# A change to a kernel

A Trainium2 kernel in raw Bass. Each change is traced through the code before it is run; then its result is given, and at the end why.

## The inputs

The reference program's inputs, by name, type and shape:

~~~text
L0_attn_x: float32 [2, 1024, 256]
L0_attn_norm_w: float32 [256]
L0_attn_norm_b: float32 [256]
L0_attn_x_proj_w: float32 [256, 256]
L0_attn_dt_proj_w: float32 [256, 128]
L0_attn_dt_proj_b: float32 [256]
L0_attn_A_log: float32 [256, 64]
L0_attn_D_param: float32 [256]
L0_attn_out_proj_w: float32 [256, 256]
L0_ffn_gate_w: float32 [64, 256]
L0_ffn_gate_bias: float32 [64]
L0_ffn_w_up_shared: float32 [256, 512]
L0_ffn_w_down_shared: float32 [512, 256]
L0_ffn_w1_experts: float32 [64, 256, 128]
L0_ffn_w2_experts: float32 [64, 128, 256]
~~~

## The kernel

This version passes the check below. Parts that the changes do not touch are left out, as marked.

~~~python
import numpy as np
import concourse.bass as bass
from concourse import mybir
from contextlib import ExitStack
P = 128
T = 2048
NBATCH = 2
L = T // NBATCH
D = 256
N = 64
RANK = 128
PERIOD = 64
EXPERTS, TOPK, GROUPS, TOPG = 64, 6, 8, 4
INTER, SHARED = 128, 512
SCALE = 2.5
EPS = 1e-5
BIG = 1e30
TT = T // P
BLK = 8
CH = D // BLK
PAIRS = CH // 2
SL = NBATCH * PAIRS
GRP = 8
NFILL = 4
PRE = 1
NPRE = PRE * SL
LATE = (BLK - 1) * SL + 3
MPI = 15
MBUF = 3
NPAIR = MPI * (BLK - 1 - PRE)
NMT = 2 * NPAIR
NXT = NMT + 4
DLEAD, GLEAD = 3, 3
assert LATE == (BLK - 1) * SL + GLEAD and NMT >= (T * TOPK + EXPERTS * (P - 1)) // P
PARTS = 3
PLOAD = 16 * (2 * PARTS + 1)
RING = 12
def state_space_and_experts(nc, x, xprojT, dtT, vecs, A_l, outT, gateT, gbias, w_up, w_down, w_exp, out):
    f32, bf16 = mybir.dt.float32, mybir.dt.bfloat16
    i32, u32 = mybir.dt.int32, mybir.dt.uint32
    ALU, ACT, AX = mybir.AluOpType, mybir.ActivationFunctionType, mybir.AxisListType
    ctx = ExitStack()
    with ctx:
        def sb(name, shape, dt=f32):
            return ctx.enter_context(nc.sbuf_tensor(name, shape, dt))
        def sem(name):
            return ctx.enter_context(nc.semaphore(name))
        parts_d = nc.dram_tensor("parts_d", (2, PARTS, D + CH, T), bf16, kind="Internal").ap()
        xg_d = nc.dram_tensor("xg_d", (NXT * P, D), f32, kind="Internal").ap()
        xs_d = nc.dram_tensor("xs_d", (T, D), f32, kind="Internal").ap()
        yg_d = nc.dram_tensor("yg_d", (NMT * P, D), f32, kind="Internal").ap()
        ys_d = nc.dram_tensor("ys_d", (D, NBATCH, L), f32, kind="Internal").ap()
        map_d = nc.dram_tensor("map_d", (2 * P, 1), u32, kind="Internal").ap()
        X = sb("X", [P, TT, D])
        AD = X[:, :, :].rearrange("p (a b) d -> p a (b d)", a=4)
        XN = sb("XN", [P, TT, D])
        xnT = sb("xnT", [P, 2, T])
        vec = sb("vec", [P, 2, 4])
        wn = sb("wn", [P, TT, TOPK])
        slot = sb("slot", [P, TOPK, TT], i32)
        emap = sb("emap", [1, 2 * P], u32)
# ... lines 62 to 65 left out
        CB = sb("CB", [P, NBATCH, PERIOD, 32])
        H = sb("H", [P, 2 * GRP, L])
        U = sb("U", [P, 4, L])
        GS = sb("GS", [P, 2, L])
        PD = sb("PD", [PARTS * CH, NBATCH, L], bf16)
        PG = sb("PG", [PARTS * CH, NBATCH, L], bf16)
        sel = sb("sel", [PARTS * CH, PAIRS, P], bf16)
        YS = sb("YS", [P, 2, 512])
        XG = sb("XG", [P, MBUF, 2, D])
        WE = sb("WE", [P, MBUF, 2, 2 * INTER + D])
        W1 = WE[:, :, :, 0:2 * INTER].rearrange("p a u (k i) -> p a u k i", k=2)
        W2 = WE[:, :, :, 2 * INTER:]
        XT = sb("XT", [P, 2, 2, P])
        RL = sb("RL", [P, 2, P])
        AS = sb("AS", [P, 2, P])
        YO = sb("YO", [P, MBUF, 2, D])
        ps = ctx.enter_context(nc.psum_tensor("ps", [P, 8, 512], f32))
        xn2T = H[:, 0:4, :].rearrange("p (h b) t -> p h (b t)", h=2)
        dpre = H[:, 4:6, :].rearrange("p b t -> p (b t)")
# ... lines 85 to 87 left out
        z_t = H[:, 7, :]
        e_t = H[:, 8, :]
        l_t = H[:, 9, :]
        u_t = H[:, 10, :]
        dtg = H[:, 11:13, :]
        res = H[:, 13:15, :]
        prt = H[:, 15, :].bitcast(bf16).rearrange("p (a t) -> p a t", a=2)
        XN2 = H[:, 8:12, :].rearrange("p a (b c) -> p (a b) c", c=D)
        prt3 = GS[:, :, :].rearrange("p a t -> p (a t)").bitcast(bf16).rearrange("p (a t) -> p a t", a=4)
# ... lines 97 to 99 left out
               XG[:, 1, :, :].rearrange("p u d -> p (u d)")]
        shared_out = [RL[:, :, :].rearrange("p u t -> p (u t)"), AS[:, :, :].rearrange("p u t -> p (u t)")]
        wo = GS[:, 0, 0:512].rearrange("p (k m) -> p k m", k=2)
        sc = H[:, 0, :]
        scb = H[:, 1, :]
        ra = H[:, 2, :]
        rb = H[:, 3, :]
        OH = H[:, 4:10, :]
        msel = H[:, 10, :]
        pos = H[:, 11, :]
        tot = H[:, 12, :]
        rc = H[:, 13, :]
        tri = H[:, 14, 0:64]
        iota_e = H[:, 14, 64:128]
        bias_b = H[:, 14, 128:192]
        small = H[:, 14, 192:1024]
        mbf = H[:, 15, 0:512].bitcast(bf16)
        ltri = H[:, 15, 512:576].bitcast(bf16)
        onesb = H[:, 15, 576:640].bitcast(bf16)
        st6 = sb("st6", [P, TT, 6])
        mv = sb("mv", [P, TT, 2])
        rstd = sb("rstd", [P, TT])
        rtmp = sb("rtmp", [P, 2, TT])
        x_in = sem("x_in")
        w_in = sem("w_in")
        w2_in = sem("w2_in")
# ... lines 126 to 131 left out
        sh_ready = sem("sh_ready")
        xs_stored = sem("xs_stored")
        zeros_stored = sem("zeros_stored")
        zero_set = sem("zero_set")
        consts = sem("consts")
# ... lines 137 to 140 left out
        job_done = sem("job_done")
# ... lines 142 to 144 left out
        act_evac = sem("act_evac")
        dve_evac = sem("dve_evac")
        proj_mm = sem("proj_mm")
        a_exp = sem("a_exp")
        z_ready = sem("z_ready")
        e_ready = sem("e_ready")
        l_ready = sem("l_ready")
        dt_ready_p = sem("dt_ready_p")
        part1_ready = sem("part1_ready")
        part2_ready = sem("part2_ready")
        split_ready = sem("split_ready")
        parts_stored = sem("parts_stored")
        oh_ready = sem("oh_ready")
        prefix_mm = sem("prefix_mm")
        map_ready = sem("map_ready")
        map_stored = sem("map_stored")
        map_loaded = sem("map_loaded")
# ... lines 162 to 200 left out
        def row(n):
            return WE[:, n % RING // 4, n % 4 // 2, n % 2 * D:(n % 2 + 1) * D]
        def at_least_0(value):
            return max(value, 0) if isinstance(value, int) else value
        def vector_tile(i):
            return i < NPRE or i >= LATE or i % 2 == 1
        def by_vector(it, c):
            if isinstance(it, int):
                return sum(vector_tile(i) for i in range(it * SL + c))
            return NPRE + (it - PRE) * (SL // 2) + c // 2
        def by_gpsimd(it, c):
            if isinstance(it, int):
                return it * SL + c - by_vector(it, c)
            return (it - PRE) * (SL // 2) + (c + 1) // 2
        def on_gpsimd(it, c):
            return not vector_tile(it * SL + c) if isinstance(it, int) else c % 2 == 0
        def two_g(it, c):
            return isinstance(it, int) and (it * SL + c < NPRE or it * SL + c >= LATE)
        def g_bank(it, c):
            return 2 + 2 * (it * SL + c) % 4 if two_g(it, c) else 2
        block = ctx.enter_context(nc.Block())
        JOBS = ([("xnT", q, "act") for q in range(8)] + [("xn2T", q, "dve") for q in range(8)]
                + [("logit", q, "act") for q in range(2)] + [("B", q, "dve") for q in range(4)]
                + [("dpre", q, "act") for q in range(4)] + [("dt", q, "dve") for q in range(8)]
                + [("C", q, "dve") for q in range(2)]
                + [("prefix", q, "dve") for q in range(4)])
        JN = {(k, q): n for n, (k, q, _) in enumerate(JOBS)}
        def job_bank(n):
            return n % 8 if n < 32 else 2 + (n - 32) % 6
        assert JN["dpre", 3] == 25 and JN["dt", 7] == 33
        STORED = [0, 6, 12, 24]
        def evac_no(n):
            return sum(1 for _, _, c in JOBS[:n + 1] if c == JOBS[n][2])
        @block.sync
        def _(sp):
            xv = x.rearrange("(k p) d -> p k d", p=P)
            for c in range(4):
                sp.dma_start(X[:, 4 * c:4 * c + 4, :], xv[:, 4 * c:4 * c + 4, :]).then_inc(x_in, 16)
            sp.dma_start(vec[:, :, :], vecs).then_inc(w_in, 16)
            sp.dma_start(Wgate, gateT).then_inc(w_in, 16)
            sp.dma_start(Wproj, xprojT).then_inc(w_in, 16)
            sp.dma_start(Wdt, dtT).then_inc(w_in, 16)
            sp.dma_start(Aneg[:, 0:P], A_l).then_inc(w_in, 16)
            sp.dma_start(wup, w_up.rearrange("(k p) m -> p k m", p=P)).then_inc(wsh_in, 16)
            sp.dma_start(wdn, w_down.rearrange("(k p) m -> p k m", p=P)).then_inc(wsh_in, 16)
            sp.wait_ge(zero_set, 1)
            zr = xg_d.rearrange("(a p) d -> p a d", p=P)
            for c in range(0, NXT, 8):
                n = min(8, NXT - c)
                sp.dma_start(zr[:, c:c + n, :], CB[:, :, :, :].rearrange("p b r m -> p (b r m)")[:, 0:n * D].rearrange("p (a d) -> p a d", d=D))\
                    .then_inc(zeros_stored, 16)
            for q in range(4):
                h, b = q // 2, q % 2
                for kind in range(2):
                    sp.wait_ge(split_ready, 2 * q + kind + 1)
                    for a in range(PARTS):
                        src = (prt[:, kind, :] if a == 2 else prt3[:, 2 * kind + a, :])
                        sp.dma_start(parts_d[kind, a, h * P:(h + 1) * P, b * L:(b + 1) * L], src)\
                            .then_inc(parts_stored, 16)
                        if h == 1:
                            sp.dma_start(parts_d[kind, a, D:D + CH, b * L:(b + 1) * L], src[0:CH, :])\
                                .then_inc(parts_stored, 16)
            sp.wait_ge(parts_stored, 16 * (24 + 12))
            def load_parts(block_no, b):
                sp.dma_start(Acur[:, b, :], Aneg[:, bass.ds(block_no * PAIRS, PAIRS)]).then_inc(s_parts[b], 16)
                for kind, dst in ((0, PD), (1, PG)):
                    for a in range(PARTS):
                        sp.dma_start(dst[a * CH:(a + 1) * CH, b, :],
                                     parts_d[kind, a, bass.ds(block_no * CH, CH), b * L:(b + 1) * L])\
                            .then_inc(s_parts[b], 16)
            sp.wait_ge(aneg_ready, 2)
            load_parts(0, 0)
            sp.dma_start(bias_b, gbias.partition_broadcast(P)).then_inc(w2_in, 16)
            sp.wait_ge(sh_ready, TT)
            sp.dma_start(xs_d.rearrange("(k p) d -> p k d", p=P), X[:, :, :]).then_inc(xs_stored, 16)
            sp.wait_ge(map_ready, 1)
            for c in range(2):
                sp.dma_start(map_d[c * P:(c + 1) * P, :],
                             small[:, 820 + c:821 + c].bitcast(u32)).then_inc(map_stored, 16)
            sp.wait_ge(map_stored, 32)
            sp.dma_start(emap[:, :], map_d.rearrange("a b -> b a")).then_inc(map_loaded, 16)
            sp.wait_ge(map_loaded, 16)
            def load_expert(m, par):
                sp.dma_start(XG[:, par, :, :],
                             xg_d[bass.ds(m * 2 * P, 2 * P), :].rearrange("(u p) d -> p u d", p=P))\
                    .then_inc(s_mx[par], 16)
                for u in range(2):
                    e = sp.value_load(emap[0:1, bass.ds(m * 2 + u, 1)], min_val=0, max_val=EXPERTS - 1)
                    sp.dma_start(WE[:, par, u, :],
                                 w_exp[bass.ds(e, 1)].rearrange("e p n -> (e p) n")).then_inc(s_mx[par], 16)
            def store_fill(F, blk, s, f):
                G = F // NFILL if isinstance(F, int) else None
                par = f % 2
                sp.wait_ge(y_evac, F + 1)
                b, half = (s // PAIRS), (s // GRP) % 2
                for d2 in range(2):
                    dst = ys_d.rearrange("(k w g q) b (f j x) -> k w b f q j g x", k=BLK, w=2, q=2, f=NFILL, j=4)
                    dst = dst[bass.ds(blk, 1), half, b, f, d2].rearrange("k j g x -> (k j) g x")
                    src = YS[d2:96 + d2 + 1:32, par, :].rearrange("j (g x) -> j g x", g=GRP)
                    sp.dma_start(dst, src).then_inc(s_ys[par], 16)
            def body(it, moe):
                for s in range(SL):
# ... lines 303 to 310 left out
                    if s % 2 == 1:
                        f = (s % GRP) // 2
                        F = (it * 4 + s // GRP - 1) * NFILL + f
# ... lines 314 to 321 left out
            for it in range(PRE):
                body(it, False)
            sp.wait_ge(scattered, 16 * TT * TOPK)
            for m in range(MBUF - 1):
                load_expert(m, m)
            with sp.Fori(PRE, BLK - 1) as it:
                body(it, True)
            sp.dma_start(XN[:, :, :], xs_d.rearrange("(k p) d -> p k d", p=P)).then_inc(x_again, 16)
            sp.wait_ge(gs_ready, by_gpsimd(BLK, 0))
            sp.wait_ge(u_pool, by_gpsimd(BLK, 0) + 2)
# ... lines 332 to 353 left out
        def _(pool):
            nc.gpsimd.memset(CB[:, :, :, :], 0.0).then_inc(zero_set, 1)
            nc.gpsimd.memset(ident[:, :], 0.0).then_inc(pchain, 1)
            nc.gpsimd.memset(sel[:, :, :], 0.0).then_inc(pchain, 1)
            pool.wait_ge(pchain, 1)
            nc.gpsimd.affine_select(out=ident[:, :], in_=ident[:, :], compare_op=ALU.not_equal, fill=1.0,
                                    base=0, pattern=[[-1, P]], channel_multiplier=1).then_inc(consts, 1)
            pool.wait_ge(pchain, 2)
            for a in range(PARTS):
                pool.wait_ge(consts, a + 1)
                v = sel[a * CH:(a + 1) * CH, :, :].rearrange("p j (h n) -> p j h n", h=2)
                nc.gpsimd.affine_select(out=v, in_=v, compare_op=ALU.not_equal, fill=1.0, base=0,
                                        pattern=[[-2, PAIRS], [-1, 2], [0, N]], channel_multiplier=1)\
                    .then_inc(consts, 1)
            pool.wait_ge(consts, 4)
            pool.wait_ge(parts_stored, 16 * (24 + 12))
            pool.wait_ge(dt_ready_p, 8)
            nc.gpsimd.memset(tri, 1.0).then_inc(pchain, 1)
            nc.gpsimd.memset(ltri, 1.0).then_inc(pchain, 1)
            nc.gpsimd.memset(onesb, 1.0).then_inc(consts, 1)
            nc.gpsimd.memset(U[:, 0, 0:1], 0.0).then_inc(u_pool, 2)
            nc.gpsimd.memset(U[:, 0, 1:2], 0.0).then_inc(moe_L2, 1)
# ... lines 376 to 378 left out
            nc.gpsimd.iota(iota_e, pattern=[[1, EXPERTS]], base=0, channel_multiplier=0,
                           allow_small_or_imprecise_dtypes=True).then_inc(consts, 1)
            nc.gpsimd.iota(small[:, 800:802], pattern=[[P, 2]], base=0, channel_multiplier=1,
                           allow_small_or_imprecise_dtypes=True).then_inc(consts, 1)
            pool.wait_ge(pchain, 4)
            tv = tri.rearrange("p (g h) -> p g h", g=GROUPS)
            nc.gpsimd.affine_select(out=tv, in_=tv, compare_op=ALU.is_gt, fill=0.0, base=0,
                                    pattern=[[1, GROUPS], [-1, GROUPS]], channel_multiplier=0)\
                .then_inc(consts, 1)
            nc.gpsimd.affine_select(out=ltri, in_=ltri, compare_op=ALU.is_gt, fill=0.0, base=0,
                                    pattern=[[1, P]], channel_multiplier=-1).then_inc(consts, 1)
            def scatter(k, t):
                pool.indirect_dma_start(xg_d, bass.IndirectOffsetOnAxis(ap=slot[:, k, t:t + 1].bitcast(u32), axis=0),
                                        XN[:, t, :], None).then_inc(scattered, 16)
            def body(it):
                for s in range(SL):
                    c = s + GLEAD - 1
                    if on_gpsimd(it, c):
                        pool.wait_ge(gs_ready, by_gpsimd(it, c) + 1)
                        pool.wait_ge(scan_done, it * SL + c - 3)
                        b = c // PAIRS % NBATCH
                        nc.gpsimd.tensor_tensor(U[:, c % 4, :], GS[:, c // 2 % 2, :], B2[:, b * L:(b + 1) * L],
                                                ALU.mult).then_inc(u_pool, 1)
            for t in range(TT):
                pool.wait_ge(sh_copied, t + 1)
                nc.gpsimd.tensor_tensor(X[:, t, :], shared_out[t % 2], X[:, t, :], ALU.add).then_inc(sh_ready, 1)
            pool.wait_ge(slots_ready, 1)
            pool.wait_ge(zeros_stored, 16 * ((NXT + 7) // 8))
            for k in range(TOPK):
                for t in range(TT):
# ... lines 409 to 414 left out
            for par in range(MBUF):
                pool.wait_ge(s_mo[par], 16 * (NPAIR // MBUF + 1))
            pool.wait_ge(s_mx[(NPAIR + 1) % MBUF], 48 * ((NPAIR + 1) // MBUF + 1))
            pool.wait_ge(s_mx[NPAIR % MBUF], 48 * (NPAIR // MBUF + 1))
            for t in range(TT):
                for k in range(TOPK):
                    n = t * TOPK + k
                    pool.wait_ge(comb, at_least_0(n - RING + 1))
                    pool.indirect_dma_start(row(n), None, yg_d,
                                            bass.IndirectOffsetOnAxis(ap=slot[:, k, t:t + 1].bitcast(u32), axis=0))\
                        .then_inc(s_g[n % RING], 16)
        @block.scalar
        def _(act):
# ... lines 428 to 430 left out
            for q in range(8):
                act.wait_ge(job_done, JN["xnT", q] + 1)
                h, g4 = q % 2, q // 2
                nc.scalar.copy(xnT[:, h, 512 * g4:512 * g4 + 512], ps[:, job_bank(JN["xnT", q]), :])\
                    .then_inc(act_evac, 1)
            for q in range(2):
                n = JN["logit", q]
                act.wait_ge(job_done, n + 1)
                nc.scalar.activation(U[:, 2, q * 512:(q + 1) * 512], ps[:, job_bank(n), :], ACT.Exp, scale=-1.0)\
                    .then_inc(act_evac, 1)
            act.wait_ge(w_in, 80)
            nc.scalar.activation(Aneg[:, 0:P], Aneg[:, 0:P], ACT.Exp).then_inc(a_exp, 1)
            for q in range(4):
                n = JN["dpre", q]
                act.wait_ge(job_done, n + 1)
                nc.scalar.copy(dpre[:, 512 * q:512 * q + 512], ps[:, job_bank(n), :]).then_inc(act_evac, 1)
            for q in range(4):
                act.wait_ge(z_ready, q + 1)
                nc.scalar.activation(e_t, e_t, ACT.Exp).then_inc(e_ready, 1)
                act.wait_ge(e_ready, 2 * q + 1)
                nc.scalar.activation(l_t, e_t, ACT.Ln, bias=1.0).then_inc(e_ready, 1)
                for kind in range(2):
                    act.wait_ge(dt_ready_p, 2 * q + kind + 1)
                    act.wait_ge(parts_stored, 16 * STORED[q])
                    nc.scalar.copy(prt3[:, 2 * kind, :], dtg[:, kind, :]).then_inc(part1_ready, 1)
                for kind in range(2):
                    act.wait_ge(part2_ready, 2 * q + kind + 1)
                    nc.scalar.copy(prt3[:, 2 * kind + 1, :], res[:, kind, :]).then_inc(part1_ready, 1)
            for s in range(2 * TT):
                q, i = s // 8, s % 8
                if i < 4:
                    n = 4 * q + i
                    act.wait_ge(up_mm, n + 1)
                    nc.scalar.activation(ps[:, s % 2, :], ps[:, s % 2, :], ACT.Relu).then_inc(up_relu, 1)
                    act.wait_ge(up_relu, n + 1)
                    nc.scalar.activation(hid[i], ps[:, s % 2, :], ACT.Square).then_inc(up_sq, 1)
                else:
                    t = 4 * q + i - 4
                    act.wait_ge(sh_mm, t + 1)
                    act.wait_ge(sh_ready, at_least_0(t - 1))
                    nc.scalar.copy(shared_out[t % 2], ps[:, s % 2, 0:D]).then_inc(sh_copied, 1)
            act.wait_ge(parts_stored, 16 * (24 + 12))
            act.wait_ge(xs_stored, 16)
            def decay(it, c):
                b, pair = c // PAIRS % NBATCH, c % PAIRS
                if pair == 0:
                    act.wait_ge(s_parts[b], (it + c // SL + 1) * PLOAD)
                act.wait_ge(scan_done, at_least_0(it * SL + c - 3))
                for k in range(2):
                    act.wait_ge(dt_bcast, 2 * (it * SL + c) + k + 1)
                    nc.scalar.activation(AD[:, c % 4, 512 * k:512 * k + 512], ps[:, k, :], ACT.Exp,
                                         scale=Acur[:, b, pair:pair + 1]).then_inc(a_ready, 1)
            def body(it, moe):
                for s in range(SL):
                    if moe and s % 2 == 0 and s // 2 < MPI:
                        act.wait_ge(moe_T, (it - PRE) * MPI + s // 2 + 1)
                        nc.scalar.copy(XT[:, :, :, :].rearrange("p u k t -> p (u k t)"), ps[:, 7, :]).then_inc(moe_xT, 1)
                    if moe and s % 2 == 1 and s // 2 < MPI:
                        act.wait_ge(moe_L1, (it - PRE) * MPI + s // 2 + 1)
# ... lines 490 to 501 left out
            def evac_fill(F, f):
                if isinstance(F, int) and F < 0:
                    return
                act.wait_ge(y_filled, F + 1)
                act.wait_ge(s_ys[f % 2], at_least_0(32 * (F // 2) if isinstance(F, int) else (F - f % 2) * 16))
                nc.scalar.copy(YS[:, f % 2, :], ps[:, 6, :]).then_inc(y_evac, 1)
            for c in range(DLEAD):
                decay(0, c)
# ... lines 510 to 517 left out
        def _(dve):
            count = [0]
            def link(ins):
                count[0] += 1
                ins.then_inc(chain, 1)
                dve.wait_ge(chain, count[0])
            V = nc.vector
            def layernorm(src, dst, ln):
                for k in range(TT):
                    if ln == 0 and k == 0:
                        dve.wait_ge(x_in, 64)
                    ins = V.bn_stats(st6[:, k, :], src[:, k, :])
                    if k == TT - 1:
                        link(ins)
                for k in range(TT):
                    ins = V.bn_aggr(mv[:, k, :], st6[:, k, :])
                link(ins)
                V.tensor_scalar(rtmp[:, 0, :], mv[:, :, 1], EPS, None, ALU.add).then_inc(stats_ready, 1)
                dve.wait_ge(sqrt_ready, ln + 1)
                link(V.reciprocal(rstd[:, :], rstd[:, :]))
                link(V.tensor_tensor(rtmp[:, 1, :], rstd[:, :], rstd[:, :], ALU.mult))
                link(V.tensor_tensor(rtmp[:, 1, :], rtmp[:, 1, :], rtmp[:, 0, :], ALU.mult))
                link(V.tensor_scalar(rtmp[:, 1, :], rtmp[:, 1, :], -0.5, 1.5, ALU.mult, ALU.add))
                link(V.tensor_tensor(rstd[:, :], rstd[:, :], rtmp[:, 1, :], ALU.mult))
                for k in range(TT):
                    ins = V.tensor_scalar(dst[:, k, :], src[:, k, :], mv[:, k, 0:1], rstd[:, k:k + 1],
                                          ALU.subtract, ALU.mult)
                ins.then_inc(xn_ready, 1)
                dve.wait_ge(xn_ready, ln + 1)
            layernorm(X, XN, 0)
            layernorm(XN, XN2, 1)
            dve.wait_ge(w_in, 80)
            for q in range(8):
                n = JN["xn2T", q]
                dve.wait_ge(job_done, n + 1)
                h, g4 = q % 2, q // 2
                V.tensor_scalar(xn2T[:, h, 512 * g4:512 * g4 + 512], ps[:, job_bank(n), :], vec[:, h, 0:1], vec[:, h, 1:2],
                                ALU.mult, ALU.add).then_inc(dve_evac, 1)
            for q in range(4):
                n = JN["B", q]
                dve.wait_ge(job_done, n + 1)
                V.tensor_copy(B2[:, 512 * q:512 * q + 512], ps[:, job_bank(n), :]).then_inc(dve_evac, 1)
            dve.wait_ge(a_exp, 1)
            V.tensor_scalar(Aneg[:, 0:P], Aneg[:, 0:P], -1.0, None, ALU.mult).then_inc(aneg_ready, 1)
            V.memset(Aneg[:, P:], 0.0).then_inc(aneg_ready, 1)
            for q in range(4):
                h, b = q // 2, q % 2
                for c in range(2):
                    n = JN["dt", 2 * q + c]
                    dve.wait_ge(job_done, n + 1)
                    ins = V.tensor_scalar(z_t[:, 512 * c:512 * c + 512], ps[:, job_bank(n), :], vec[:, h, 2:3], None, ALU.add)
                    ins.then_inc(dve_evac, 1)
                dve.wait_ge(dve_evac, evac_no(n))
                V.scalar_tensor_tensor(e_t, z_t, -1.0, z_t, ALU.mult, ALU.min).then_inc(z_ready, 1)
                dve.wait_ge(e_ready, 2 * q + 2)
                link(V.tensor_scalar(u_t, e_t, 1.0, None, ALU.add))
                link(V.scalar_tensor_tensor(u_t, u_t, -1.0, e_t, ALU.add, ALU.subtract))
                link(V.tensor_tensor(l_t, l_t, u_t, ALU.subtract))
                V.scalar_tensor_tensor(dtg[:, 0, :], z_t, 0.0, l_t, ALU.max, ALU.add).then_inc(dt_ready_p, 1)
                dve.wait_ge(dt_ready_p, 2 * q + 1)
                V.tensor_tensor(dtg[:, 1, :], dtg[:, 0, :], xn2T[:, h, b * L:(b + 1) * L], ALU.mult)\
                    .then_inc(dt_ready_p, 1)
                for kind in range(2):
                    dve.wait_ge(part1_ready, 4 * q + kind + 1)
                    dve.wait_ge(dt_ready_p, 2 * q + kind + 1)
                    V.tensor_tensor(res[:, kind, :], dtg[:, kind, :], prt3[:, 2 * kind, :], ALU.subtract)\
                        .then_inc(part2_ready, 1)
                for kind in range(2):
                    dve.wait_ge(part1_ready, 4 * q + 2 + kind + 1)
                    dve.wait_ge(parts_stored, 16 * STORED[q])
                    V.tensor_tensor(prt[:, kind, :], res[:, kind, :], prt3[:, 2 * kind + 1, :], ALU.subtract)\
                        .then_inc(split_ready, 1)
            dve.wait_ge(zeros_stored, 16 * ((NXT + 7) // 8))
            for b in range(2):
                n = JN["C", b]
                dve.wait_ge(job_done, n + 1)
                V.tensor_copy(CB[0:N, b, :, 0], ps[0:N, job_bank(n), 0:PERIOD])
                V.tensor_copy(CB[N:P, b, :, 1], ps[N:P, job_bank(n), 0:PERIOD]).then_inc(dve_evac, 1)
            dve.wait_ge(split_ready, 8)
            dve.wait_ge(act_evac, evac_no(JN["dpre", 3]))
            dve.wait_ge(w2_in, 16)
            dve.wait_ge(consts, 9)
            dve.wait_ge(parts_stored, 16 * 36)
            t8 = lambda a: a.rearrange("p (g e) -> p g e", e=8)
            t64 = lambda a: a.rearrange("p (t e) -> p t e", e=EXPERTS)
            g1, g2, g3, gs, pen = (small[:, 128 * n:128 * n + 128] for n in range(5))
            link(V.tensor_scalar(sc, U[:, 2, :], 1.0, None, ALU.add))
            link(V.reciprocal(sc, sc))
            link(V.tensor_tensor(t64(scb), t64(sc), bias_b.unsqueeze(1).broadcast_to((P, TT, EXPERTS)), ALU.add))
            bc8 = lambda a: a.unsqueeze(2).broadcast_to((P, P, 8))
            link(V.tensor_reduce(g1, t8(scb), AX.X, ALU.max))
            link(V.tensor_tensor(t8(ra), t8(scb), bc8(g1), ALU.is_equal))
# ... lines 610 to 637 left out
            link(V.tensor_copy(idf, idx))
            iob = iota_e.unsqueeze(1).broadcast_to((P, TT, EXPERTS))
            for k in range(TOPK):
                link(V.tensor_tensor(t64(OH[:, k, :]), iob, idf[:, :, k:k + 1].broadcast_to((P, TT, EXPERTS)),
                                     ALU.is_equal))
                link(V.tensor_tensor(ra, OH[:, k, :], sc, ALU.mult))
                link(V.tensor_reduce(wn[:, :, k], t64(ra), AX.X, ALU.add))
                if k == 1:
                    link(V.tensor_tensor(msel, OH[:, 0, :], OH[:, 1, :], ALU.add))
                elif k > 1:
                    link(V.tensor_tensor(msel, msel, OH[:, k, :], ALU.add))
            V.tensor_copy(mbf, msel).then_inc(oh_ready, 1)
            wsum = small[:, 640:656]
            link(V.tensor_reduce(wsum, wn[:, :, :], AX.X, ALU.add))
            link(V.tensor_scalar(wsum, wsum, 1e-20, None, ALU.add))
# ... lines 653 to 655 left out
            for q in range(4):
                n = JN["prefix", q]
                dve.wait_ge(job_done, n + 1)
                dst = pos if q < 2 else tot
                V.tensor_copy(dst[:, 512 * (q % 2):512 * (q % 2) + 512], ps[:, job_bank(n), :]).then_inc(dve_evac, 1)
            dve.wait_ge(dve_evac, evac_no(JN["prefix", 3]))
            run = t64(rb)
            link(V.tensor_copy(run[:, 0, :], t64(tot)[:, 0, :]))
# ... lines 664 to 680 left out
                link(V.tensor_scalar(one, incl, small[:, 800 + c:801 + c], None, ALU.is_le))
                link(V.tensor_reduce(small[:, 810 + c:811 + c], one, AX.X, ALU.add))
            link(V.tensor_scalar(small[:, 810:812], small[:, 810:812], float(EXPERTS - 1), None, ALU.min))
            V.tensor_copy(small[:, 820:822].bitcast(u32), small[:, 810:812]).then_inc(map_ready, 1)
            for k in range(TOPK):
                link(V.tensor_tensor(ra, OH[:, k, :], pos, ALU.mult))
                link(V.tensor_reduce(rc[:, 256 + 16 * k:272 + 16 * k], t64(ra), AX.X, ALU.add))
            V.tensor_copy(slot[:, :, :], rc[:, 256:256 + 96].rearrange("p (k t) -> p k t", k=TOPK))\
                .then_inc(slots_ready, 1)
            dve.wait_ge(map_stored, 32)
            dve.wait_ge(slots_ready, 1)
            def product(it, c):
                b = c // PAIRS % NBATCH
                dve.wait_ge(g_bcast, it * SL + c + 1)
                if two_g(it, c):
                    dve.wait_ge(scan_done, at_least_0(it * SL + c - 3))
                V.tensor_tensor(U[:, c % 4, :].rearrange("p (a c) -> p a c", a=2), ps[:, g_bank(it, c):g_bank(it, c) + 2, :],
                                B2[:, b * L:(b + 1) * L].rearrange("p (a c) -> p a c", a=2), ALU.mult)\
                    .then_inc(g_dve, 1)
            def scan(it, s):
                if s % GRP == 0:
                    dve.wait_ge(y_filled, at_least_0((it * 4 + s // GRP - 1) * NFILL))
                if on_gpsimd(it, s):
                    dve.wait_ge(u_pool, by_gpsimd(it, s) + 3)
                else:
                    dve.wait_ge(g_dve, by_vector(it, s) + 1)
                dve.wait_ge(a_ready, 2 * (it * SL + s + 1))
                V.tensor_tensor_scan(H[:, (s // GRP % 2) * GRP + s % GRP, :],
                                     AD[:, s % 4, :], U[:, s % 4, :], 0.0, ALU.mult, ALU.add).then_inc(scan_done, 1)
            def body(it, moe):
                for s in range(SL):
# ... lines 712 to 723 left out
                    if moe and s % 2 == 1 and j < MPI:
                        dve.wait_ge(moe_relu, m + 1)
                        V.tensor_tensor(AS[:, :, :], RL[:, :, :], RL[:, :, :], ALU.mult).then_inc(moe_sq, 1)
                    if isinstance(it, int) and it == BLK - 1 and s >= 1:
                        for n in range(TT * TOPK * (s - 1) // (SL - 1), TT * TOPK * s // (SL - 1)):
                            combine(n)
            def combine(n):
                t, k = n // TOPK, n % TOPK
                dve.wait_ge(s_g[n % RING], 16 * (n // RING + 1))
                if n:
                    dve.wait_ge(comb, n)
                else:
                    dve.wait_ge(x_again, 16)
                V.scalar_tensor_tensor(XN[:, t, :], row(n), wn[:, t, k:k + 1], XN[:, t, :], ALU.mult, ALU.add)\
                    .then_inc(comb, 1)
# ... lines 739 to 745 left out
            for h in range(2):
                dve.wait_ge(s_yT, 16 * (h + 1))
                for b in range(2):
                    yv = H[:, 4 + 2 * h + b, :].rearrange("p (r c) -> p r c", r=PERIOD)
                    xv = xnT[:, h, b * L:(b + 1) * L].rearrange("p (c r) -> p r c", r=PERIOD)
                    zv = H[:, 2 * h + b, :].rearrange("p (c r) -> p r c", r=PERIOD)
                    V.scalar_tensor_tensor(zv, xv, vec[:, h, 3:4], yv, ALU.mult, ALU.add).then_inc(z2_ready, 1)
            if True:
                dve.wait_ge(comb, TT * TOPK)
# ... lines 755 to 763 left out
        def _(pe):
# ... lines 765 to 785 left out
            for n, (kind, q, _) in enumerate(JOBS):
                if (kind, q) == ("prefix", 0):
                    pe.wait_ge(wsh_in, 32)
                    pe.wait_ge(act_evac, evac_no(JN["dpre", 3]))
                    for s in range(2 * TT):
                        shared_step(s)
                bank = ps[:, job_bank(n), :]
                last = n - 8 if n < 32 else n - 6
                if n >= 8 and JOBS[last][2] == "act":
                    pe.wait_ge(act_evac, evac_no(last))
                elif n >= 8:
                    pe.wait_ge(dve_evac, evac_no(last))
                if kind in ("xnT", "xn2T"):
                    if q == 0:
                        pe.wait_ge(consts, 1)
                        pe.wait_ge(xn_ready, 1 if kind == "xnT" else 2)
                    src = XN if kind == "xnT" else XN2
                    h, g4 = q % 2, q // 2
# ... lines 804 to 806 left out
                elif kind == "logit":
                    if q == 0:
                        pe.wait_ge(w_in, 80)
                        pe.wait_ge(act_evac, 8)
                    for j in range(8):
                        t = 8 * q + j
# ... lines 813 to 815 left out
                elif kind in ("B", "C", "dpre"):
                    if (kind, q) == ("B", 0):
                        pe.wait_ge(dve_evac, 8)
                    m0 = {"dpre": 0, "B": P, "C": 2 * P}[kind]
                    for k in range(2):
# ... lines 821 to 826 left out
                elif kind == "dt":
                    if q == 0:
                        pe.wait_ge(act_evac, evac_no(JN["dpre", 3]))
                    h, tq = q // 4, q % 4
                    ins = mm(bank, Wdt[:, h * P:(h + 1) * P], dpre[:, 512 * tq:512 * tq + 512], start=True, stop=True)
                else:
                    if q == 0:
                        pe.wait_ge(oh_ready, 1)
                        pe.wait_ge(consts, 9)
                    ins = mm(bank, ltri if q < 2 else onesb, mbf[:, 512 * (q % 2):512 * (q % 2) + 512],
                             start=True, stop=True)
                ins.then_inc(job_done, 1)
            pe.wait_ge(dve_evac, evac_no(JN["prefix", 3]))
            pe.wait_ge(act_evac, evac_no(JN["dpre", 3]))
            def y_quarter(f, s, b, qq, last):
                hb = H[:, (s // GRP % 2) * GRP:(s // GRP % 2) * GRP + GRP, :]\
                    .rearrange("p g (c r) -> p g c r", r=PERIOD)
                for j in range(4):
                    r = f * 16 + j * 4 + qq
                    o = ps[32 * j:32 * j + 32, 6, :].rearrange("p (g a c) -> p g a c", g=GRP, a=4)[:, :, qq, :]
                    ins = mm(o, CB[:, b, r, :], hb[:, :, :, r], start=True, stop=True)
                if last:
                    ins.then_inc(y_filled, 1)
            def bcast_dt(it, c):
                b, pair = c // PAIRS % NBATCH, c % PAIRS
                if pair == 0:
                    pe.wait_ge(s_parts[b], (it + c // SL + 1) * PLOAD)
                for k in range(2):
                    pe.wait_ge(a_ready, at_least_0(2 * (it * SL + c - 1) + k + 1))
                    mm(ps[:, k, :], sel[:, pair, :], PD[:, b, 512 * k:512 * k + 512],
                       start=True, stop=True).then_inc(dt_bcast, 1)
            def bcast_g(it, c):
                b, pair = c // PAIRS % NBATCH, c % PAIRS
# ... lines 860 to 935 left out
def kernel(**inputs):
# ... lines 937 to 941 left out
    def rows(m):
        return m.reshape(2, P, -1).transpose(1, 0, 2)
# ... lines 944 to 959 left out
    args = [nc.dram_tensor(k, v.shape, mybir.dt.from_np(v.dtype), kind="ExternalInput").ap() for k, v in arrays.items()]
    args.append(nc.dram_tensor("out_dram", (T, D), mybir.dt.float32, kind="ExternalOutput").ap())
# ... lines 962 to 965 left out
~~~

## The check

Each version is built for the chip and then run in the instruction-level simulator with its race detector on. The run must end, and the outputs must be finite and agree with the reference within bounds. A version can fail by a data race, a semaphore race, a deadlock, NaN or inf, wrong values, a read of memory that it has not written, or a refusal by the build. The simulator fills memory that was never written with NaN and refuses most reads of bytes that still belong to an earlier tile. The race detector takes semaphore waits and drains, with what follows from them, as order. Queue order serves between TensorE's matmuls and transposes, except in the row-tile case below; on another engine it does not order a compute instruction's write after an earlier compute instruction's read, whatever the distance. It also counts as data races, when nothing orders them, two engines on one PSUM bank and 32-partition quadrant, reads included; two matmuls from different row tiles of one tiling mode into one bank and quadrant; and two Pool instructions in which different Q7 cores both read or both write the same 16 partitions, the cores being counted from each operand's start partition. A wait on an engine's compute instruction covers its earlier compute instructions. Most reads of SBUF or PSUM bytes last written under another tensor's name are refused, padding included.

## Change 1, to the kernel above

~~~diff
--- before.py
+++ after.py
@@ -100,12 +100,11 @@
                XG[:, 1, :, :].rearrange("p u d -> p (u d)")]
         shared_out = [RL[:, :, :].rearrange("p u t -> p (u t)"), AS[:, :, :].rearrange("p u t -> p (u t)")]
         wo = GS[:, 0, 0:512].rearrange("p (k m) -> p k m", k=2)
-        sc = H[:, 0, :]
-        scb = H[:, 1, :]
-        ra = H[:, 2, :]
-        rb = H[:, 3, :]
-        OH = H[:, 4:10, :]
-        msel = H[:, 10, :]
+        sc = U[:, 2, :]
+        scb = U[:, 0, :]
+        ra = U[:, 1, :]
+        rb = H[:, 7, :]
+        OH = [H[:, 8 + k // 2, k % 2 * 512:(k % 2 + 1) * 512].bitcast(bf16) for k in range(TOPK)]
         pos = H[:, 11, :]
         tot = H[:, 12, :]
         rc = H[:, 13, :]
@@ -113,10 +112,10 @@
         iota_e = H[:, 14, 64:128]
         bias_b = H[:, 14, 128:192]
         small = H[:, 14, 192:1024]
-        mbf = H[:, 15, 0:512].bitcast(bf16)
         ltri = H[:, 15, 512:576].bitcast(bf16)
         onesb = H[:, 15, 576:640].bitcast(bf16)
         st6 = sb("st6", [P, TT, 6])
+        mapv = sb("mapv", [P, 2], u32)
         mv = sb("mv", [P, TT, 2])
         rstd = sb("rstd", [P, TT])
         rtmp = sb("rtmp", [P, 2, TT])
@@ -219,15 +218,14 @@
         def g_bank(it, c):
             return 2 + 2 * (it * SL + c) % 4 if two_g(it, c) else 2
         block = ctx.enter_context(nc.Block())
-        JOBS = ([("xnT", q, "act") for q in range(8)] + [("xn2T", q, "dve") for q in range(8)]
-                + [("logit", q, "act") for q in range(2)] + [("B", q, "dve") for q in range(4)]
-                + [("dpre", q, "act") for q in range(4)] + [("dt", q, "dve") for q in range(8)]
-                + [("C", q, "dve") for q in range(2)]
-                + [("prefix", q, "dve") for q in range(4)])
+        JOBS = ([("xnT", q, "act") for q in range(8)] + [("logit", q, "act") for q in range(2)]
+                + [("xn2T", q, "dve") for q in range(8)] + [("B", q, "dve") for q in range(4)]
+                + [("dpre", q, "act") for q in range(4)] + [("C", q, "dve") for q in range(2)]
+                + [("prefix", q, "dve") for q in range(4)] + [("dt", q, "dve") for q in range(8)])
         JN = {(k, q): n for n, (k, q, _) in enumerate(JOBS)}
         def job_bank(n):
             return n % 8 if n < 32 else 2 + (n - 32) % 6
-        assert JN["dpre", 3] == 25 and JN["dt", 7] == 33
+        assert JN["dpre", 3] == 25 and JN["dt", 0] == 32
         STORED = [0, 6, 12, 24]
         def evac_no(n):
             return sum(1 for _, _, c in JOBS[:n + 1] if c == JOBS[n][2])
@@ -243,14 +241,25 @@
             sp.dma_start(Aneg[:, 0:P], A_l).then_inc(w_in, 16)
             sp.dma_start(wup, w_up.rearrange("(k p) m -> p k m", p=P)).then_inc(wsh_in, 16)
             sp.dma_start(wdn, w_down.rearrange("(k p) m -> p k m", p=P)).then_inc(wsh_in, 16)
+            sp.dma_start(bias_b, gbias.partition_broadcast(P)).then_inc(w2_in, 16)
             sp.wait_ge(zero_set, 1)
             zr = xg_d.rearrange("(a p) d -> p a d", p=P)
             for c in range(0, NXT, 8):
                 n = min(8, NXT - c)
                 sp.dma_start(zr[:, c:c + n, :], CB[:, :, :, :].rearrange("p b r m -> p (b r m)")[:, 0:n * D].rearrange("p (a d) -> p a d", d=D))\
                     .then_inc(zeros_stored, 16)
+            sp.wait_ge(map_ready, 1)
+            for c in range(2):
+                sp.dma_start(map_d[c * P:(c + 1) * P, :],
+                             mapv[:, c:c + 1]).then_inc(map_stored, 16)
+            sp.wait_ge(map_stored, 32)
+            sp.dma_start(emap[:, :], map_d.rearrange("a b -> b a")).then_inc(map_loaded, 16)
+            sp.wait_ge(map_loaded, 16)
             for q in range(4):
                 h, b = q // 2, q % 2
+                if q == 2:
+                    sp.wait_ge(sh_ready, TT)
+                    sp.dma_start(xs_d.rearrange("(k p) d -> p k d", p=P), X[:, :, :]).then_inc(xs_stored, 16)
                 for kind in range(2):
                     sp.wait_ge(split_ready, 2 * q + kind + 1)
                     for a in range(PARTS):
@@ -270,16 +279,6 @@
                             .then_inc(s_parts[b], 16)
             sp.wait_ge(aneg_ready, 2)
             load_parts(0, 0)
-            sp.dma_start(bias_b, gbias.partition_broadcast(P)).then_inc(w2_in, 16)
-            sp.wait_ge(sh_ready, TT)
-            sp.dma_start(xs_d.rearrange("(k p) d -> p k d", p=P), X[:, :, :]).then_inc(xs_stored, 16)
-            sp.wait_ge(map_ready, 1)
-            for c in range(2):
-                sp.dma_start(map_d[c * P:(c + 1) * P, :],
-                             small[:, 820 + c:821 + c].bitcast(u32)).then_inc(map_stored, 16)
-            sp.wait_ge(map_stored, 32)
-            sp.dma_start(emap[:, :], map_d.rearrange("a b -> b a")).then_inc(map_loaded, 16)
-            sp.wait_ge(map_loaded, 16)
             def load_expert(m, par):
                 sp.dma_start(XG[:, par, :, :],
                              xg_d[bass.ds(m * 2 * P, 2 * P), :].rearrange("(u p) d -> p u d", p=P))\
@@ -366,8 +365,6 @@
                                         pattern=[[-2, PAIRS], [-1, 2], [0, N]], channel_multiplier=1)\
                     .then_inc(consts, 1)
             pool.wait_ge(consts, 4)
-            pool.wait_ge(parts_stored, 16 * (24 + 12))
-            pool.wait_ge(dt_ready_p, 8)
             nc.gpsimd.memset(tri, 1.0).then_inc(pchain, 1)
             nc.gpsimd.memset(ltri, 1.0).then_inc(pchain, 1)
             nc.gpsimd.memset(onesb, 1.0).then_inc(consts, 1)
@@ -444,18 +441,6 @@
                 n = JN["dpre", q]
                 act.wait_ge(job_done, n + 1)
                 nc.scalar.copy(dpre[:, 512 * q:512 * q + 512], ps[:, job_bank(n), :]).then_inc(act_evac, 1)
-            for q in range(4):
-                act.wait_ge(z_ready, q + 1)
-                nc.scalar.activation(e_t, e_t, ACT.Exp).then_inc(e_ready, 1)
-                act.wait_ge(e_ready, 2 * q + 1)
-                nc.scalar.activation(l_t, e_t, ACT.Ln, bias=1.0).then_inc(e_ready, 1)
-                for kind in range(2):
-                    act.wait_ge(dt_ready_p, 2 * q + kind + 1)
-                    act.wait_ge(parts_stored, 16 * STORED[q])
-                    nc.scalar.copy(prt3[:, 2 * kind, :], dtg[:, kind, :]).then_inc(part1_ready, 1)
-                for kind in range(2):
-                    act.wait_ge(part2_ready, 2 * q + kind + 1)
-                    nc.scalar.copy(prt3[:, 2 * kind + 1, :], res[:, kind, :]).then_inc(part1_ready, 1)
             for s in range(2 * TT):
                 q, i = s // 8, s % 8
                 if i < 4:
@@ -469,6 +454,18 @@
                     act.wait_ge(sh_mm, t + 1)
                     act.wait_ge(sh_ready, at_least_0(t - 1))
                     nc.scalar.copy(shared_out[t % 2], ps[:, s % 2, 0:D]).then_inc(sh_copied, 1)
+            for q in range(4):
+                act.wait_ge(z_ready, q + 1)
+                nc.scalar.activation(e_t, e_t, ACT.Exp).then_inc(e_ready, 1)
+                act.wait_ge(e_ready, 2 * q + 1)
+                nc.scalar.activation(l_t, e_t, ACT.Ln, bias=1.0).then_inc(e_ready, 1)
+                for kind in range(2):
+                    act.wait_ge(dt_ready_p, 2 * q + kind + 1)
+                    act.wait_ge(parts_stored, 16 * STORED[q])
+                    nc.scalar.copy(prt3[:, 2 * kind, :], dtg[:, kind, :]).then_inc(part1_ready, 1)
+                for kind in range(2):
+                    act.wait_ge(part2_ready, 2 * q + kind + 1)
+                    nc.scalar.copy(prt3[:, 2 * kind + 1, :], res[:, kind, :]).then_inc(part1_ready, 1)
             act.wait_ge(parts_stored, 16 * (24 + 12))
             act.wait_ge(xs_stored, 16)
             def decay(it, c):
@@ -546,6 +543,15 @@
                 dve.wait_ge(xn_ready, ln + 1)
             layernorm(X, XN, 0)
             layernorm(XN, XN2, 1)
+            dve.wait_ge(act_evac, evac_no(JN["logit", 1]))
+            dve.wait_ge(w2_in, 16)
+            dve.wait_ge(consts, 9)
+            t8 = lambda a: a.rearrange("p (g e) -> p g e", e=8)
+            t64 = lambda a: a.rearrange("p (t e) -> p t e", e=EXPERTS)
+            g1, g2, g3, gs, pen = (small[:, 128 * n:128 * n + 128] for n in range(5))
+            link(V.tensor_scalar(sc, sc, 1.0, None, ALU.add))
+            link(V.reciprocal(sc, sc))
+            link(V.tensor_tensor(t64(scb), t64(sc), bias_b.unsqueeze(1).broadcast_to((P, TT, EXPERTS)), ALU.add))
             dve.wait_ge(w_in, 80)
             for q in range(8):
                 n = JN["xn2T", q]
@@ -560,50 +566,6 @@
             dve.wait_ge(a_exp, 1)
             V.tensor_scalar(Aneg[:, 0:P], Aneg[:, 0:P], -1.0, None, ALU.mult).then_inc(aneg_ready, 1)
             V.memset(Aneg[:, P:], 0.0).then_inc(aneg_ready, 1)
-            for q in range(4):
-                h, b = q // 2, q % 2
-                for c in range(2):
-                    n = JN["dt", 2 * q + c]
-                    dve.wait_ge(job_done, n + 1)
-                    ins = V.tensor_scalar(z_t[:, 512 * c:512 * c + 512], ps[:, job_bank(n), :], vec[:, h, 2:3], None, ALU.add)
-                    ins.then_inc(dve_evac, 1)
-                dve.wait_ge(dve_evac, evac_no(n))
-                V.scalar_tensor_tensor(e_t, z_t, -1.0, z_t, ALU.mult, ALU.min).then_inc(z_ready, 1)
-                dve.wait_ge(e_ready, 2 * q + 2)
-                link(V.tensor_scalar(u_t, e_t, 1.0, None, ALU.add))
-                link(V.scalar_tensor_tensor(u_t, u_t, -1.0, e_t, ALU.add, ALU.subtract))
-                link(V.tensor_tensor(l_t, l_t, u_t, ALU.subtract))
-                V.scalar_tensor_tensor(dtg[:, 0, :], z_t, 0.0, l_t, ALU.max, ALU.add).then_inc(dt_ready_p, 1)
-                dve.wait_ge(dt_ready_p, 2 * q + 1)
-                V.tensor_tensor(dtg[:, 1, :], dtg[:, 0, :], xn2T[:, h, b * L:(b + 1) * L], ALU.mult)\
-                    .then_inc(dt_ready_p, 1)
-                for kind in range(2):
-                    dve.wait_ge(part1_ready, 4 * q + kind + 1)
-                    dve.wait_ge(dt_ready_p, 2 * q + kind + 1)
-                    V.tensor_tensor(res[:, kind, :], dtg[:, kind, :], prt3[:, 2 * kind, :], ALU.subtract)\
-                        .then_inc(part2_ready, 1)
-                for kind in range(2):
-                    dve.wait_ge(part1_ready, 4 * q + 2 + kind + 1)
-                    dve.wait_ge(parts_stored, 16 * STORED[q])
-                    V.tensor_tensor(prt[:, kind, :], res[:, kind, :], prt3[:, 2 * kind + 1, :], ALU.subtract)\
-                        .then_inc(split_ready, 1)
-            dve.wait_ge(zeros_stored, 16 * ((NXT + 7) // 8))
-            for b in range(2):
-                n = JN["C", b]
-                dve.wait_ge(job_done, n + 1)
-                V.tensor_copy(CB[0:N, b, :, 0], ps[0:N, job_bank(n), 0:PERIOD])
-                V.tensor_copy(CB[N:P, b, :, 1], ps[N:P, job_bank(n), 0:PERIOD]).then_inc(dve_evac, 1)
-            dve.wait_ge(split_ready, 8)
-            dve.wait_ge(act_evac, evac_no(JN["dpre", 3]))
-            dve.wait_ge(w2_in, 16)
-            dve.wait_ge(consts, 9)
-            dve.wait_ge(parts_stored, 16 * 36)
-            t8 = lambda a: a.rearrange("p (g e) -> p g e", e=8)
-            t64 = lambda a: a.rearrange("p (t e) -> p t e", e=EXPERTS)
-            g1, g2, g3, gs, pen = (small[:, 128 * n:128 * n + 128] for n in range(5))
-            link(V.tensor_scalar(sc, U[:, 2, :], 1.0, None, ALU.add))
-            link(V.reciprocal(sc, sc))
-            link(V.tensor_tensor(t64(scb), t64(sc), bias_b.unsqueeze(1).broadcast_to((P, TT, EXPERTS)), ALU.add))
             bc8 = lambda a: a.unsqueeze(2).broadcast_to((P, P, 8))
             link(V.tensor_reduce(g1, t8(scb), AX.X, ALU.max))
             link(V.tensor_tensor(t8(ra), t8(scb), bc8(g1), ALU.is_equal))
@@ -638,15 +600,17 @@
             link(V.tensor_copy(idf, idx))
             iob = iota_e.unsqueeze(1).broadcast_to((P, TT, EXPERTS))
             for k in range(TOPK):
-                link(V.tensor_tensor(t64(OH[:, k, :]), iob, idf[:, :, k:k + 1].broadcast_to((P, TT, EXPERTS)),
-                                     ALU.is_equal))
-                link(V.tensor_tensor(ra, OH[:, k, :], sc, ALU.mult))
+                V.tensor_tensor(t64(OH[k]), iob, idf[:, :, k:k + 1].broadcast_to((P, TT, EXPERTS)),
+                                ALU.is_equal).then_inc(oh_ready, 1)
+                dve.wait_ge(oh_ready, k + 1)
+                link(V.tensor_tensor(ra, OH[k], sc, ALU.mult))
                 link(V.tensor_reduce(wn[:, :, k], t64(ra), AX.X, ALU.add))
-                if k == 1:
-                    link(V.tensor_tensor(msel, OH[:, 0, :], OH[:, 1, :], ALU.add))
-                elif k > 1:
-                    link(V.tensor_tensor(msel, msel, OH[:, k, :], ALU.add))
-            V.tensor_copy(mbf, msel).then_inc(oh_ready, 1)
+            dve.wait_ge(zeros_stored, 16 * ((NXT + 7) // 8))
+            for b in range(2):
+                n = JN["C", b]
+                dve.wait_ge(job_done, n + 1)
+                V.tensor_copy(CB[0:N, b, :, 0], ps[0:N, job_bank(n), 0:PERIOD])
+                V.tensor_copy(CB[N:P, b, :, 1], ps[N:P, job_bank(n), 0:PERIOD]).then_inc(dve_evac, 1)
             wsum = small[:, 640:656]
             link(V.tensor_reduce(wsum, wn[:, :, :], AX.X, ALU.add))
             link(V.tensor_scalar(wsum, wsum, 1e-20, None, ALU.add))
@@ -681,13 +645,41 @@
                 link(V.tensor_scalar(one, incl, small[:, 800 + c:801 + c], None, ALU.is_le))
                 link(V.tensor_reduce(small[:, 810 + c:811 + c], one, AX.X, ALU.add))
             link(V.tensor_scalar(small[:, 810:812], small[:, 810:812], float(EXPERTS - 1), None, ALU.min))
-            V.tensor_copy(small[:, 820:822].bitcast(u32), small[:, 810:812]).then_inc(map_ready, 1)
+            V.tensor_copy(mapv[:, :], small[:, 810:812]).then_inc(map_ready, 1)
             for k in range(TOPK):
-                link(V.tensor_tensor(ra, OH[:, k, :], pos, ALU.mult))
+                link(V.tensor_tensor(ra, OH[k], pos, ALU.mult))
                 link(V.tensor_reduce(rc[:, 256 + 16 * k:272 + 16 * k], t64(ra), AX.X, ALU.add))
             V.tensor_copy(slot[:, :, :], rc[:, 256:256 + 96].rearrange("p (k t) -> p k t", k=TOPK))\
                 .then_inc(slots_ready, 1)
-            dve.wait_ge(map_stored, 32)
+            for q in range(4):
+                h, b = q // 2, q % 2
+                for c in range(2):
+                    n = JN["dt", 2 * q + c]
+                    dve.wait_ge(job_done, n + 1)
+                    ins = V.tensor_scalar(z_t[:, 512 * c:512 * c + 512], ps[:, job_bank(n), :], vec[:, h, 2:3], None, ALU.add)
+                    ins.then_inc(dve_evac, 1)
+                dve.wait_ge(dve_evac, evac_no(n))
+                V.scalar_tensor_tensor(e_t, z_t, -1.0, z_t, ALU.mult, ALU.min).then_inc(z_ready, 1)
+                dve.wait_ge(e_ready, 2 * q + 2)
+                link(V.tensor_scalar(u_t, e_t, 1.0, None, ALU.add))
+                link(V.scalar_tensor_tensor(u_t, u_t, -1.0, e_t, ALU.add, ALU.subtract))
+                link(V.tensor_tensor(l_t, l_t, u_t, ALU.subtract))
+                V.scalar_tensor_tensor(dtg[:, 0, :], z_t, 0.0, l_t, ALU.max, ALU.add).then_inc(dt_ready_p, 1)
+                dve.wait_ge(dt_ready_p, 2 * q + 1)
+                V.tensor_tensor(dtg[:, 1, :], dtg[:, 0, :], xn2T[:, h, b * L:(b + 1) * L], ALU.mult)\
+                    .then_inc(dt_ready_p, 1)
+                for kind in range(2):
+                    dve.wait_ge(part1_ready, 4 * q + kind + 1)
+                    dve.wait_ge(dt_ready_p, 2 * q + kind + 1)
+                    V.tensor_tensor(res[:, kind, :], dtg[:, kind, :], prt3[:, 2 * kind, :], ALU.subtract)\
+                        .then_inc(part2_ready, 1)
+                for kind in range(2):
+                    dve.wait_ge(part1_ready, 4 * q + 2 + kind + 1)
+                    dve.wait_ge(parts_stored, 16 * STORED[q])
+                    V.tensor_tensor(prt[:, kind, :], res[:, kind, :], prt3[:, 2 * kind + 1, :], ALU.subtract)\
+                        .then_inc(split_ready, 1)
+            dve.wait_ge(split_ready, 8)
+            dve.wait_ge(parts_stored, 16 * 36)
             dve.wait_ge(slots_ready, 1)
             def product(it, c):
                 b = c // PAIRS % NBATCH
@@ -831,12 +823,13 @@
                     ins = mm(bank, Wdt[:, h * P:(h + 1) * P], dpre[:, 512 * tq:512 * tq + 512], start=True, stop=True)
                 else:
                     if q == 0:
-                        pe.wait_ge(oh_ready, 1)
+                        pe.wait_ge(oh_ready, TOPK)
                         pe.wait_ge(consts, 9)
-                    ins = mm(bank, ltri if q < 2 else onesb, mbf[:, 512 * (q % 2):512 * (q % 2) + 512],
-                             start=True, stop=True)
+                    for k in range(TOPK):
+                        ins = mm(bank, ltri if q < 2 else onesb, OH[k][:, 512 * (q % 2):512 * (q % 2) + 512],
+                                 start=(k == 0), stop=(k == TOPK - 1))
                 ins.then_inc(job_done, 1)
-            pe.wait_ge(dve_evac, evac_no(JN["prefix", 3]))
+            pe.wait_ge(dve_evac, evac_no(JN["dt", 7]))
             pe.wait_ge(act_evac, evac_no(JN["dpre", 3]))
             def y_quarter(f, s, b, qq, last):
                 hb = H[:, (s // GRP % 2) * GRP:(s // GRP % 2) * GRP + GRP, :]\
~~~

### Trace

1. The hunks in order.
   - Aliases: `sc`, `scb`, `ra` move to U[2], U[0], U[1]; `rb` to H[7]; `OH` becomes six bf16 halves of H[8..10]; `msel`, `mbf` go.
   - `mapv` [P,2] u32 is new.
   - `JOBS` is reordered.
   - SP: the bias load comes early, the map store and load come before the part stores, and the xs_d store comes at q == 2.
   - Pool loses two waits before `tri`.
   - ACT: the shared-expert loop precedes the dt loop.
   - DVE: routing precedes dt, C evacuation sits in routing, `oh_ready` counts to 6, `act_evac` and `map_stored` waits go.
   - PE: each prefix job is six accumulating matmuls; the final wait names dt 7.

2. Job numbers: xnT 0-7, logit 8-9, xn2T 10-17, B 18-21, dpre 22-25, C 26-27, prefix 28-31, dt 32-39. Both parts of the assertion hold (25 and 32). Banks: logit 0,1; dpre 6,7,0,1; C 2,3; prefix 4-7; dt 2-7,2,3. Does `last` name the previous owner of each bank? n=16 gives 8 (bank 0, ACT, count 9); n=30 gives 22 (bank 6, ACT); n=32 gives 26 (bank 2, DVE, 13); n=37 gives 31 (bank 7); n=38 gives 32 (bank 2). Every one matches.

3. Evacuation counts on DVE: xn2T 8, B 12, C 14, prefix 18, dt 26. The program order is xn2T, B, C, prefix, dt, so `evac_no(JN["prefix", 3])` = 18 and the first dt pair waits for 20, both reached in order. `pe.wait_ge(dve_evac, 8)` before B still means all xn2T. On ACT the order is xnT 8, logit 10, dpre 14; logit's wait for 8 is right.

4. Shared steps use banks 0 and 1. PE waits for 14 ACT evacuations first, which covers dpre 24 and 25 in those banks. C uses 2 and 3, prefix 4-7, so the overlap with routing touches no common bank. Could `bcast_dt` later meet ACT's last shared copy? It waits for `s_parts[0]`, whose load follows SP's `sh_ready >= TT`, itself after all `sh_copied`; ordered.

5. Deadlock question: DVE now stops before xn2T evacuation at `act_evac >= 10`, `w2_in`, `consts >= 9`. PE reaches logit with only ACT's xnT evacuations and `w_in`. SP issues the bias load before any wait. Pool's printed increments are 1, then 3 for `sel`, `onesb`, two iotas, `tri`, `ltri`: 9, now without parts waits. None depends on later DVE work.

6. Next cycle candidate: prefix needs shared steps. PE does C first, then shared; ACT has passed dpre and runs shared; Pool adds with `sh_copied`. DVE meanwhile gives six `oh_ready` increments and evacuates C, already computed. SP waits at `map_ready`, which DVE gives after prefix with no part store needed. Then ACT is in its dt loop when `z_ready` arrives. At q=1, `parts_stored >= 96` needs six stores from q=0; SP is past the map. At q=2 SP waits for `sh_ready` 16, already attainable. No cycle in the printed lines.

7. Live data in H: xn2T (0-3) and dpre (4,5) must survive routing. `rb` is H[7], OH is H[8..10], `pos` 11, `tot` 12, `rc` 13. None touches 0-5. XN2 occupies 8-11 and is read by the xn2T transposes; DVE waits for `job_done` of all eight before it goes on to OH, so those reads are over. H[7] was already overwritten by `z_t` before the dt and C jobs finished, so Wdt and Wproj cannot lie there.

8. U: ACT writes both halves of U[2] before count 10, all 1024 columns. Pool's `memset(U[:, 0, 0:1]...)` now comes early; DVE writes `scb` in U[0] after `consts >= 9`, and a later Pool increment covers the two memsets. So this early write meets no race. ra in U[1] has linked write and read on every trip. The first `product` comes after all of that.

9. OH: k=0 occupies H[8] f32 columns 0:512, k=1 columns 512:1024, k=5 the second half of H[10]; each bitcast gives 1024 bf16 columns. Values 0 and 1 are exact. DVE reads OH[k] after `oh_ready >= k+1`; PE after 6. Each prefix job takes 512 columns, start at k=0 and stop at k=5, one bank, fp32 sums. The PSUM rule of the Trainium skill, that the first matmul clears the bits and the rest add, is met; no second group opens in that bank. The sum equals the old `msel` product.

10. dt after routing overwrites routing storage. z_t over `rb`: the reads of rb were followed by links. e_t over OH[0]: DVE reads linked, PE's reads covered by prefix `job_done`. l_t by ACT over OH[2], OH[3]: ACT has `z_ready`, after those waits. dtg over pos and tot: linked reads. `res[:, 0, :]` is over `rc`, read by the `slot` copy whose `slots_ready` wait now comes later. Is that a write after read without order? DVE waits for `dve_evac` 20, `z_ready` responses and `dt_ready_p` before writing res, all increments from DVE instructions after the slot copy, so they cover it. `prt` over ltri and onesb: PE's prefix is done.

11. Removed `map_stored` wait: the DMA reads `mapv`, which is written once by DVE before `map_ready` and never again. Source [P,1] u32 matches map_d rows. Removed `act_evac` dpre wait: scans into H[4..5] follow PE's dt jobs, which waited for it. `split_ready` 8 and `parts_stored` 36 remain. The stores into parts_d still number 36.

12. C evacuation waits for `zeros_stored` before it writes CB; PE's final wait of 26 covers it before `y_quarter`. AD over X: `decay` waits for `xs_stored`.

13. Bias and Pool constants now enter H[14] and H[15] early. XN2 ends at H[11]; dtg, res and prt, which reach into 12-15, are all later. The aliases at lines 85 to 87 are unseen, as are routing lines 610-637 and 664-680 and `shared_step`. `mapv` adds 8 bytes; the total cannot be formed.

14. Weighing: no printed fault. The riskiest new access is dt's `res` over `rc` and `small` with the late slots wait, closed by `dve.wait_ge(dt_ready_p, 2 * q + kind + 1)`; next is Pool's early U[0] memset, closed by `dve.wait_ge(consts, 9)`. The forecast is a pass, with residual doubt in the unseen aliases.

Verdict before the run: it passes the check (chance of passing: 83 in 100).

### Result

The version passed the check.

## Why change 1 passed

A near version deadlocked:

~~~text
DeadlockException: Deadlock detected!
simulate(): machine quiescent with 36 timeline(s) still parked — deadlock:
  core 0 I-1580: parked on SemWait { wait: SyncWait { sync_type: semaphore, id: 139, ant_name: Some("slots_ready"), wait_mode: sem_ge_imm, wait_value: Some(1), wait_reg: None }, receive_overhead_ns: 8 }
  core 0 I-2538: parked on SemWait { wait: SyncWait { sync_type: semaphore, id: 126, ant_name: Some("z_ready"), wait_mode: sem_ge_imm, wait_value: Some(1), wait_reg: None }, receive_overhead_ns: 8 }
[cut]
~~~

From that version to this one:

~~~diff
--- before.py
+++ after.py
@@ -606,4 +606,10 @@
                 link(V.tensor_tensor(ra, OH[k], sc, ALU.mult))
                 link(V.tensor_reduce(wn[:, :, k], t64(ra), AX.X, ALU.add))
+            dve.wait_ge(zeros_stored, 16 * ((NXT + 7) // 8))
+            for b in range(2):
+                n = JN["C", b]
+                dve.wait_ge(job_done, n + 1)
+                V.tensor_copy(CB[0:N, b, :, 0], ps[0:N, job_bank(n), 0:PERIOD])
+                V.tensor_copy(CB[N:P, b, :, 1], ps[N:P, job_bank(n), 0:PERIOD]).then_inc(dve_evac, 1)
             wsum = small[:, 640:656]
             link(V.tensor_reduce(wsum, wn[:, :, :], AX.X, ALU.add))
@@ -646,10 +652,4 @@
             V.tensor_copy(slot[:, :, :], rc[:, 256:256 + 96].rearrange("p (k t) -> p k t", k=TOPK))\
                 .then_inc(slots_ready, 1)
-            dve.wait_ge(zeros_stored, 16 * ((NXT + 7) // 8))
-            for b in range(2):
-                n = JN["C", b]
-                dve.wait_ge(job_done, n + 1)
-                V.tensor_copy(CB[0:N, b, :, 0], ps[0:N, job_bank(n), 0:PERIOD])
-                V.tensor_copy(CB[N:P, b, :, 1], ps[N:P, job_bank(n), 0:PERIOD]).then_inc(dve_evac, 1)
             for q in range(4):
                 h, b = q // 2, q % 2
~~~

The easiest place to break is the count of `dve_evac`. It counts evacuations in the order in which DVE executes them, while `evac_no` counts them in `JOBS` order. `JOBS` now puts C before prefix, so `dve.wait_ge(dve_evac, evac_no(JN["prefix", 3]))` waits for 8 + 4 + 2 + 4 = 18. Here the two `CB` copies with `.then_inc(dve_evac, 1)` stand after the `OH[k]` loop and before the prefix copies, so 18 is reached.

In the near version they stand after the `slots_ready` increment. When DVE reaches that wait, only 8 + 4 + 4 = 16 increments exist, and the two missing ones are behind it on its own queue. DVE therefore never gives `slots_ready` or `z_ready`. The message shows waits for both, each for value 1, which fit Pool and ACT. DVE's own parked wait is not in the lines shown; the printed code puts it at this wait for 18.

PE would be likely to stop too: dt job 36 reuses the bank of job 30 and needs 17.

The rule comes from the code: where an engine waits for its own increments, a cumulative threshold is reached only if every increment that it counts precedes the wait in that engine's program.

On a chip. No chip run of this version is shown, and a pass in the simulator leaves that open.

The trace in hindsight. Step 3 decided it: it gave 8, 12, 14, 18, 26 and matched the DVE program order against the prefix wait of 18 and the first dt wait of 20. All of these recount correctly. Step 14 ranked `res` over `rc` as riskiest instead, which is closed, but is not what the near run shows.

Step 10 is false in "all increments from DVE instructions": the responses to `z_ready` are `e_ready` increments from `nc.scalar.activation`. The `dve_evac` and `dt_ready_p` waits still cover the `slot` copy.

Steps 7 and 13 rested on the left-out aliases and routing lines, step 5 on Pool's partly left-out block. The pass settles those doubts for the simulator only.

To carry over. When jobs counted by one cumulative semaphore are reordered, list the increments in the consuming engine's program order and check that every one counted by a threshold stands before that engine's own wait for it.
